# A change to a kernel

A Trainium2 kernel in raw Bass. Each change is traced through the code before it is run; then its result is given, and at the end why.

## The inputs

From the reference program:

~~~python
kernel_name = 'mk_adaln_ffn_d2_seqx_r4_a8d78d'
~~~

The reference program's inputs, by name, type and shape:

~~~text
x: float32 [8, 512, 256]
itok_B_0_3: int32 [8]
itok_B_0_8: int32 [8]
L0_cond_lora_A: float32 [4, 16, 256]
L0_cond_lora_B: float32 [4, 256, 16]
L0_cond_lang_embed: float32 [4, 256]
L0_ffn_clip_x: float32 [1]
L0_ffn_clip_down: float32 [1]
L0_ffn_w_gate: float32 [704, 256]
L0_ffn_w_up: float32 [704, 256]
L0_ffn_w_down: float32 [256, 704]
L1_cond_W1: float32 [10, 256, 64]
L1_cond_b1: float32 [10, 64]
L1_cond_W2: float32 [10, 64, 256]
L1_cond_b2: float32 [10, 256]
L1_cond_gamma: float32 [10, 256]
L1_cond_beta: float32 [10, 256]
L1_ffn_Wr: float32 [256, 9]
L1_ffn_Wg: float32 [9, 256, 704]
L1_ffn_Wu: float32 [9, 256, 704]
L1_ffn_Wd: float32 [9, 704, 256]
~~~

## The kernel

This version passes the check below. Parts that the changes do not touch are left out, as marked.

~~~python
from contextlib import ExitStack
import concourse.bass as bass
from concourse import mybir
P = 128
T = 4096
H = 256
I = 704
NB = 8
# ... lines 9 to 19 stand in the diff
ALU = mybir.AluOpType
# ... lines 21 to 23 left out
I32 = mybir.dt.int32
F16 = mybir.dt.float16
AX = mybir.AxisListType.X
# ... lines 27 to 31 left out
SLOT = 6 * H
SOLO = 5
LOW = 2 * 32 + 2 + P
AHEAD = 6
def build_program(nc, xT, id0, id1, low, clips, wg, wu, wd, W1, b1, W2, b2, gam, bet,
                  LT, Wr, Wg, Wu, Wd, out):
    ctx = ExitStack()
    with ctx:
        Xs = nc.dram_tensor("rows", (ROWS, PAY), F32, kind="Internal").ap()
        big = ctx.enter_context(nc.sbuf_tensor("big", [P, E * EW], F32))
        small = ctx.enter_context(nc.sbuf_tensor("small", [P, 14000], F32))
        ps = ctx.enter_context(nc.psum_tensor("ps", [P, 8, 512], F32))
# ... lines 44 to 46 left out
        def carve(base, at, shape, dt=F32):
            n = 1
            for s in shape:
                n *= s
            words = n if dt not in (BF16, F16) else (n + 1) // 2
            v = base[:, at[0]:at[0] + words]
            at[0] += words
            if dt != F32:
                v = v.bitcast(dt)
            if dt in (BF16, F16):
                v = v[:, 0:n]
            if len(shape) == 2:
                v = v.rearrange("p (a b) -> p a b", a=shape[0])
            if len(shape) == 3:
                v = v.rearrange("p (a b c) -> p a b c", a=shape[0], b=shape[1])
            return v
# ... lines 63 to 70 left out
        base = carve(small, a, [E])
# ... lines 72 to 74 left out
        first_silu = carve(small, a, [2])
# ... lines 76 to 82 stand in the diff
        ids = carve(small, a, [16], I32)
        cl = carve(small, a, [2])
        sig = carve(small, a, [2])
        sc = carve(small, a, [16])
# ... lines 87 to 95 left out
        padT = carve(small, a, [PAY])
# ... lines 97 to 102 left out
        perm = carve(small, a, [E + 1])
        permI = carve(small, a, [E], I32)
        io9 = carve(small, a, [E])
        xsc = carve(small, a, [8])
# ... lines 107 to 114 stand in the diff
        xin = carve(big, [3456], [NB, 2, 512])
        al = [1400]
        LA = carve(big, al, [NB, LOW])
# ... lines 118 to 133 left out
        hq = carve(big, a7, [2, 6, 256], BF16)
# ... lines 135 to 137 left out
        hT1 = carve(small, a, [2, 256])
# ... lines 139 to 142 left out
        rstd = [carve(small, a, [2, 2]) for _ in range(2)]
        pay_at = a[0]
        pay = [carve(small, a, [4, PAY]) for _ in range(4)]
        Lg, Eq, L2, pos = [carve(small, a, [4, E]) for _ in range(4)]
        ohF = carve(small, a, [8 * E])
        df = carve(small, a, [4])
# ... lines 149 to 157 stand in the diff
        TG = carve(small, a, [NB, P + 2 * EC])
        bWr = carve(small, a, [NB * E])
        W2G = carve(small, a, [NB * EC])
# ... lines 161 to 167 stand in the diff
        assert al[0] <= 1400
        a = [common]
        ag = [common]
        hTE = [carve(small, ag, [11, P], F16) for _ in range(2)]
# ... lines 172 to 178 left out
        U = [carve(small, a, [TILES]) for _ in range(3)]
        assert a[0] <= pay_at
        xs = [carve(small, a, [PAY]) for _ in range(5)]
        xh = [carve(small, a, [2, H], F16) for _ in range(2)]
        xsT = [carve(small, a, [4, P], F16) for _ in range(2)]
        hid = [carve(small, a, [I]) for _ in range(2)]
# ... lines 185 to 191 stand in the diff
        raw8 = carve(small, a, [SLOT])
        assert a[0] <= 14000, a
        eb = [3 * EW + 6 * SLOT]
        hTEe = [carve(big, eb, [11, P], F16) for _ in range(3)]
        xse = [carve(big, eb, [PAY]) for _ in range(5)]
        xhe = [carve(big, eb, [2, H], F16) for _ in range(2)]
        xsTe = [carve(big, eb, [4, P], F16) for _ in range(2)]
        hide = [carve(big, eb, [I]) for _ in range(2)]
# ... lines 200 to 206 stand in the diff
            return lambda t: (first if t < SOLO else later)[t % len(later)]
        hB = bigf[:, 0:8 * 3072].rearrange("p (b c n) -> p b c n", b=8, c=6)
        cT = bigf[:, 8 * 3072:8 * 3072 + 8192].rearrange("p (b c) -> p b c", b=8)
        stage = bigf[:, 8 * EW:8 * EW + 4352]
        stg = stage[:, 0:1536].rearrange("p (c n) -> p c n", c=6)
        stu = stage[:, 1536:3072].rearrange("p (c n) -> p c n", c=6)
# ... lines 213 to 227 stand in the diff
                self.e, self.seen, self.n = e, {}, {}
            def wait_ge(self, name, value):
                if value > self.seen.get(name, 0):
                    self.seen[name] = value
                    self.e.wait_ge(S[name], value)
            def up(self, name):
                self.n[name] = self.n.get(name, 0) + 1
                return self.n[name]
        POOL_ONES, POOL_NEG, POOL_PAD, POOL_ID, POOL_IDH, POOL_TG = 3, 6, 20, 21, 22, 25
# ... lines 237 to 241 left out
        def use(s, ring):
            return s // ring + 1
# ... lines 244 to 246 left out
        def batch(of, b):
            if 0 <= b < NB:
                of(b)
        def hq_after(s):
            return 2 * (s + 1) if s < EARLY else EARLY + s + 1
# ... lines 252 to 267 left out
        load_at = {t: t - 5 for t in range(SOLO + 2, TILES)}
# ... lines 269 to 277 left out
        def halves_out(n):
# ... lines 279 to 281 left out
            hi, lo = bigf[:, o:o + w], bigf[:, o + w:o + 2 * w]
# ... lines 283 to 303 left out
        def bc9(v, inner):
            return v.rearrange("p (a n) -> p a n", a=1).to_broadcast([P, E, E]) if inner else v.rearrange(
                "p (n a) -> p n a", a=1).to_broadcast([P, E, E])
        def turned(j, k):
            return ps[:, (2 if j == 2 else 6) + k, :].bitcast(BF16)
        psx = ps[:, 4, :].bitcast(F16)
        def gated_chunk(c0, n):
            return ps[:, 5 if c0 < 5 else 6 if c0 < 8 else 4, :].bitcast(F16)[:, P * ((c0 - 5) % 3 if c0 >= 5 else c0):][:, 0:P * n]
# ... lines 312 to 318 stand in the diff
        a72 = step9.rearrange("p (a n) -> p a n", a=1).to_broadcast([P, TILES, E])
# ... lines 320 to 326 stand in the diff
        @block.sync
        def _(e):
# ... lines 329 to 361 left out
            def store_x1(s):
                w.wait_ge("x1", s + 1)
# ... lines 364 to 378 stand in the diff
                if n < AHEAD:
# ... lines 380 to 388 stand in the diff
                if j < 2:
                    e.dma_start(v, (Wg, Wu)[j][x_].rearrange("a p n -> p (a n)")).then_inc(s, 16)
                else:
                    v3 = v.rearrange("p (c n) -> p c n", c=6)
# ... lines 393 to 414 stand in the diff
                w.wait_ge("dn", t - 2)
                if t >= SOLO:
                    w.wait_ge("oneof", 1)
                e.dma_start_transpose(out=hTE_(t), in_=hh_(t)).then_inc(S[f"hT{t % 3}"], 16)
            e.dma_start(ids[0:1, 0:8], id0).then_inc(S["ids"], 16)
            e.dma_start(ids[0:1, 8:16], id1).then_inc(S["ids"], 16)
# ... lines 421 to 428 left out
            e.dma_start(std, wd.rearrange("(c p) i -> p c i", p=P)).then_inc(S["wd"], 16)
# ... lines 430 to 432 left out
                load_xk(s)
# ... lines 434 to 461 stand in the diff
                        load_piece(n + 3)
                for n in pieces(t - 2):
                    if 3 * E - 3 <= n < 3 * E - 1:
# ... lines 465 to 473 stand in the diff
                    load_piece(3 * E - 3)
            w.wait_ge("add1", 16 * (TILES // 2))
            w.wait_ge("add0", 16 * (TILES // 2))
# ... lines 477 to 484 stand in the diff
            off = {}
# ... lines 486 to 492 left out
            def keep_busy(n, bank):
                for _ in range(n):
                    e.matmul(ps[:, bank, :], onesb, onesb.rearrange("p (a n) -> p a n", a=1).to_broadcast([P, 4, P]), start=True, stop=True)
# ... lines 496 to 504 left out
            def expand(b):
# ... lines 506 to 511 left out
                m.then_inc(S["pc"], 1)
            def across(sc_value):
                w.wait_ge("sc", sc_value)
                w.wait_ge("const", POOL_PAD)
                w.wait_ge("wev", 2)
                e.matmul(ps[:, 7, 0:P], onesf, spread, start=True, stop=True).then_inc(S["par"], 1)
# ... lines 518 to 523 stand in the diff
                    o = 9 * t if t < 4 else 64
                    for u in range(min(t + 1, 4)):
# ... lines 526 to 531 stand in the diff
                w.wait_ge("rg", RG_ALL)
                w.wait_ge("const", POOL_TG)
# ... lines 534 to 717 left out
            for b in range(NB + 1):
# ... lines 719 to 726 left out
                if b < NB:
                    keep_busy(3, 0)
                step(adapter_in, 2 * b + 1)
                step(logits_and_rows, 2 * b + 1)
# ... lines 731 to 737 stand in the diff
# ... lines 738 to 742 left out
            for t in range(TILES + 3):
# ... lines 744 to 749 left out
                if 3 <= t <= TILES:
# ... lines 751 to 756 stand in the diff
# ... lines 757 to 765 left out
        def _(e):
# ... lines 767 to 831 left out
            def piece_sum(n):
                w.wait_ge(*in_after(n))
                if n == 0:
                    w.wait_ge("hq", hq_after(ST - 1))
                if n >= 9:
                    w.wait_ge("lo", n - 2 if n >= 3 * E - 3 else AHEAD)
                e.activation(halves_out(n)[0], slot_in(n), ACT.Square, accum_out=col(wsum, n)).then_inc(S["hsum"], 1)
# ... lines 839 to 844 stand in the diff
                w.wait_ge(f"xs{t % 5}", 16 * use(t, 5))
                w.wait_ge("xp", t - 1)
                e.activation(xh_(t)[:, 0, :], xs_(t)[:, 0:H], ACT.Copy).then_inc(S["xhi"], 1)
            def silu(t):
                w.wait_ge("gate", t + 1)
# ... lines 850 to 960 left out
        def _(e):
            w = Once(e)
            placed = {}
            def quantise_w(j):
                st, sem, n, qb = ((stg, "wg", 6, qg), (stu, "wu", 6, qg), (std, "wd", 2, qd))[j]
# ... lines 966 to 990 left out
                e.tensor_reduce(sc[:, at_:at_ + 1], parts, AX, ALU.max).then_inc(S["sc"], 1)
                w.wait_ge("sc", w.up("sc"))
                w.wait_ge("const", POOL_ID)
                e.tensor_scalar(spread, ident, sc[:, at_:at_ + 1], None, ALU.mult).then_inc(S["sc"], 1)
                w.up("sc")
                w.wait_ge("par", n + 1)
                e.tensor_reduce(sc[:, at_ + 1:at_ + 2], ps[:, 7, 0:P], AX, ALU.max).then_inc(S["sc"], 1)
                w.wait_ge("sc", w.up("sc"))
                w.wait_ge("sig", 1)
                e.tensor_scalar(sc[:, at_:at_ + 1], sc[:, at_ + 1:at_ + 2], sig[:, n:n + 1], 1.0 / 127.0, ALU.mult, ALU.mult).then_inc(S["sc"], 1)
# ... lines 1001 to 1075 left out
                    e.tensor_scalar(hq[:, s % 2], hB_of(s), MAGIC + 127.0, MAGIC, ALU.min, ALU.subtract).then_inc(S["hq"], 1)
                    w.wait_ge("hq", 2 * s + 1)
                    e.tensor_scalar(hq[:, s % 2], hq[:, s % 2], -128.0, None, ALU.max).then_inc(S["hq"], 1)
                else:
                    w.wait_ge("hu", s - EARLY + 1)
                    e.tensor_scalar(hq[:, s % 2], hq[:, s % 2], 255.0, -128.0, ALU.min, ALU.add).then_inc(S["hq"], 1)
# ... lines 1082 to 1093 left out
                e.tensor_tensor(base, ps[:, 6, 192:201], base, ALU.add).then_inc(S["pos"], 1)
            def gain(s):
                b, r = s // 2, s % 2
                pv = pay[b % 4][:, 2 * r:2 * r + 2, :]
                o = 2 + 2 * r
                w.wait_ge("ad", s + 1)
                w.wait_ge("lgt", b)
                w.wait_ge("sq", s - 1)
# ... lines 1102 to 1109 stand in the diff
            def logits(b):
# ... lines 1111 to 1113 left out
                if b:
                    w.wait_ge("rt", placed["L2"])
# ... lines 1116 to 1120 left out
            def affine(s):
                b, r = s // 2, s % 2
                pv = pay[b % 4][:, 2 * r:2 * r + 2, :]
# ... lines 1124 to 1131 left out
                e.tensor_reduce(m1, Lg, AX, ALU.max).then_inc(S["rt"], 1)
                w.wait_ge("rt", w.up("rt"))
                e.tensor_tensor(Eq, Lg, bc(m1), ALU.is_equal).then_inc(S["rt"], 1)
                w.wait_ge("rt", w.up("rt"))
                e.tensor_tensor(Eq, Eq, D4, ALU.mult).then_inc(S["rt"], 1)
                w.wait_ge("rt", w.up("rt"))
                e.tensor_reduce(k1, Eq, AX, ALU.max).then_inc(S["rt"], 1)
                w.wait_ge("rt", w.up("rt"))
                e.tensor_tensor(oh1, D4, bc(k1), ALU.is_equal).then_inc(S["rt"], 1)
                w.wait_ge("rt", w.up("rt"))
                e.scalar_tensor_tensor(L2, oh1, -3.0e38, Lg, ALU.mult, ALU.add).then_inc(S["rt"], 1)
                placed["L2"] = w.up("rt")
                w.wait_ge("rt", placed["L2"])
                e.tensor_reduce(m2, L2, AX, ALU.max).then_inc(S["rt"], 1)
# ... lines 1146 to 1149 left out
                e.tensor_tensor(Eq, L2, bc(m2), ALU.is_equal).then_inc(S["rt"], 1)
                w.wait_ge("rt", w.up("rt"))
                e.tensor_tensor(Eq, Eq, D4, ALU.mult).then_inc(S["rt"], 1)
                w.wait_ge("rt", w.up("rt"))
                e.tensor_reduce(k2, Eq, AX, ALU.max).then_inc(S["rt"], 1)
                w.wait_ge("rt", w.up("rt"))
                e.tensor_tensor(oh2, D4, bc(k2), ALU.is_equal).then_inc(S["rt"], 1)
# ... lines 1157 to 1159 left out
            def payload(b):
                pv = pay[b % 4]
                w.wait_ge("ex", b + 1)
                e.tensor_scalar(ws, exd, 1.0, None, ALU.add).then_inc(S["rt"], 1)
                m_ws = w.up("rt")
                w.wait_ge("place", b + 1)
                e.tensor_tensor(poh.rearrange("p (k t n) -> p k t n", k=2, t=4), ohF.rearrange("p (k t n) -> p k t n", k=2, t=4),
                                pos.rearrange("p (a t) n -> p a t n", a=1).to_broadcast([P, 2, 4, E]), ALU.mult).then_inc(S["rt"], 1)
                m_poh = w.up("rt")
                w.wait_ge("rt", m_ws)
# ... lines 1170 to 1186 stand in the diff
                w.wait_ge("pm", w.up("pm"))
                e.scalar_tensor_tensor(key, key, 16.0, D4[:, 0, :], ALU.mult, ALU.add).then_inc(S["pm"], 1)
                w.wait_ge("pm", w.up("pm"))
                e.tensor_tensor(cmp9, bc9(key, True), bc9(key, False), ALU.is_gt).then_inc(S["pm"], 1)
                w.wait_ge("pm", w.up("pm"))
                e.tensor_reduce(key, cmp9, AX, ALU.add).then_inc(S["pm"], 1)
                w.wait_ge("pm", w.up("pm"))
                e.tensor_tensor(hot9, bc9(key, True), bc9(io9, False), ALU.is_equal).then_inc(S["pm"], 1)
                w.wait_ge("pm", w.up("pm"))
                e.tensor_tensor(cmp9, hot9, bc9(io9, True), ALU.mult).then_inc(S["pm"], 1)
                w.wait_ge("pm", w.up("pm"))
                e.tensor_reduce(perm[:, 0:E], cmp9, AX, ALU.add).then_inc(S["pm"], 1)
                w.wait_ge("pm", w.up("pm"))
                e.tensor_copy(permI, perm[:, 0:E]).then_inc(S["perm"], 1)
            def first_tiles():
                e.tensor_scalar(row5, perm[:, 0:1], float(REG), None, ALU.mult).then_inc(S["pm"], 1)
# ... lines 1203 to 1209 stand in the diff
                w.wait_ge("htopp", n + 1)
                e.tensor_scalar(un.bitcast(I32), top(n).bitcast(I32), 1, EXPO, ALU.logical_shift_right, ALU.bitwise_and).then_inc(S["hsc"], 1)
                w.wait_ge("hsc", w.up("hsc"))
                e.tensor_scalar(un, un, 2.0 ** -113, 2.0 ** 49, ALU.max, ALU.mult).then_inc(S["hsc"], 1)
                w.wait_ge("hsc", w.up("hsc"))
# ... lines 1215 to 1217 left out
                    e.tensor_scalar(col(wunx, n), un, xsc[:, 4:5], None, ALU.mult).then_inc(S["hsc"], 1)
                    w.up("hsc")
            def piece_lo(n, part):
                pw = PW[n % 3]
                hi, lo = halves_out(n)
# ... lines 1223 to 1234 left out
                e.scalar_tensor_tensor(U[j][:, t0:TILES], one_of[:, t0:TILES, k], src, U[j][:, t0:TILES], ALU.mult, ALU.add).then_inc(S["U"], 1)
            def table_counts():
                e.tensor_tensor(cnt, base, RB, ALU.subtract).then_inc(S["tb"], 1)
# ... lines 1238 to 1241 left out
                e.tensor_scalar(tmp, cnt, 1.0 / 128, 127.0 / 256, ALU.mult, ALU.add).then_inc(S["tb"], 1)
                w.wait_ge("tb", w.up("tb"))
                e.tensor_scalar(nt, tmp, MAGIC, MAGIC, ALU.add, ALU.subtract).then_inc(S["tb"], 1)
                m = w.up("tb")
                e.tensor_tensor(step9, perm[:, 1:E + 1], perm[:, 0:E], ALU.subtract).then_inc(S["tb"], 1)
                m_step = w.up("tb")
                w.wait_ge("tb", m)
                e.tensor_tensor(srt9, hot9, bc9(nt, True), ALU.mult).then_inc(S["tb"], 1)
                w.wait_ge("tb", w.up("tb"))
                e.tensor_reduce(nts, srt9, AX, ALU.add).then_inc(S["tb"], 1)
                m = w.up("tb")
                w.wait_ge("tb", m_step)
                e.tensor_scalar(step9, step9, float(REG), None, ALU.mult).then_inc(S["tb"], 1)
                m_step = w.up("tb")
                w.wait_ge("tb", m_step)
                e.scalar_tensor_tensor(step9, nts, -128.0, step9, ALU.mult, ALU.add).then_inc(S["tb"], 1)
                placed["step9"] = w.up("tb")
                e.tensor_tensor_scan(cum, one9, nts, 0.0, ALU.mult, ALU.add).then_inc(S["tb"], 1)
                placed["cum"] = w.up("tb")
            def table_rows():
                w.wait_ge("tb", placed["cum"])
                e.tensor_tensor(GE, i72, c72, ALU.is_ge).then_inc(S["tb"], 1)
                w.wait_ge("tb", w.up("tb"))
                w.wait_ge("tb", placed["step9"])
                e.tensor_tensor(GA, GE, a72, ALU.mult).then_inc(S["tb"], 1)
                w.wait_ge("tb", w.up("tb"))
                e.tensor_reduce(r72, GA, AX, ALU.add).then_inc(S["tb"], 1)
# ... lines 1269 to 1277 stand in the diff
                w.wait_ge("tb", w.up("tb"))
                e.tensor_scalar(d72[:, 0:1], e72[:, 0:1], float(E), None, ALU.is_equal)
                e.tensor_tensor(d72[:, 1:TILES], e72[:, 1:TILES], e72[:, 0:TILES - 1], ALU.subtract).then_inc(S["tb"], 1)
                w.wait_ge("tb", w.up("tb"))
                e.tensor_scalar(e72, e72, float(E - 1), float(2 * EW), ALU.min, ALU.mult).then_inc(S["tb"], 1)
                w.wait_ge("tb", w.up("tb"))
                e.tensor_copy(offI, e72).then_inc(S["offI"], 1)
                e.tensor_copy(turnI, d72).then_inc(S["turnI"], 1)
            def table_scales():
# ... lines 1287 to 1295 left out
                e.tensor_tensor(xh_(t)[:, 1, :], xs_(t)[:, 0:H], xh_(t)[:, 0, :], ALU.subtract).then_inc(S["xlo"], 1)
# ... lines 1297 to 1299 left out
                e.tensor_copy(xsT_(t), psx[:, 0:4 * P].rearrange("p (k n) -> p k n", k=4)).then_inc(S["xsT"], 1)
# ... lines 1301 to 1314 left out
                e.scalar_tensor_tensor(v, ps[:, 2:4, 0:352], factor(t, 1), v, ALU.mult, ALU.mult).then_inc(S["hid"], 1)
# ... lines 1316 to 1319 left out
                e.tensor_scalar(c[:, 1:2].bitcast(I32), c[:, 0:1].bitcast(I32), EXPO, None, ALU.bitwise_and).then_inc(S["hsc2"], 1)
                w.wait_ge("hsc2", 3 * t + 1)
                e.tensor_scalar(c[:, 1:2], c[:, 1:2], 2.0 ** -100, 2.0 ** -14, ALU.max, ALU.mult).then_inc(S["hsc2"], 1)
# ... lines 1323 to 1336 left out
                e.tensor_scalar(yw_(t), ps[:, down_bank(t), 0:H], wt_(t)[:, 3:4], factor(t, 2), ALU.mult, ALU.mult).then_inc(S["yw"], 1)
# ... lines 1338 to 1362 left out
            for n in range(6 * NB):
                b, c = divmod(n, 6)
                s = n % 4
# ... lines 1366 to 1373 stand in the diff
                if n >= 2 and (c == 4 if n + 1 > 6 * NB - 2 else c % 2):
# ... lines 1375 to 1383 left out
            for b in range(-1, NB):
# ... lines 1385 to 1396 left out
                batch(logits, b - 1)
                batch(first_choice, b - 1)
                step(clip_h, 2 * b + 2)
                batch(second_choice, b - 1)
                step(gain, 2 * b)
# ... lines 1402 to 1411 stand in the diff
            piece_scale(1)
# ... lines 1413 to 1417 left out
            affine(ST - 1)
            positions(last)
            payload(last)
# ... lines 1421 to 1431 stand in the diff
                if t == TILES:
# ... lines 1433 to 1451 left out
                    evac_gated(t - 2)
# ... lines 1453 to 1459 stand in the diff
        @block.gpsimd
        def _(e):
            w = Once(e)
            loose = dict(channel_multiplier=0, allow_small_or_imprecise_dtypes=True)
            def products(n):
# ... lines 1465 to 1500 stand in the diff
                if t >= SOLO:
                    w.wait_ge("turnI", 1)
                    w.wait_ge(f"add{t % 2}", 16 * use(t - 2, 2))
                    v = e.value_load(turnI[0:1, t:t + 1], min_val=0, max_val=E + 1)
                    with e.If_ne(e.to_reg(v), 0):
                        e.wait_ge(S[f"add{(t - 1) % 2}"], 16 * use(t - 1, 2))
# ... lines 1507 to 1519 stand in the diff
            e.memset(onesb, 1.0).then_inc(S["const"], 1)
            e.memset(onesf, 1.0).then_inc(S["const"], 1)
# ... lines 1522 to 1528 stand in the diff
            e.affine_select(out=tri, in_=tri, compare_op=ALU.is_ge, fill=1.0, base=0, pattern=[[-1, P]],
                            channel_multiplier=1).then_inc(S["const"], 1)
            e.iota(D4, [[0, 4], [-1, E]], base=E, **loose).then_inc(S["const"], 1)
            e.iota(RB, [[REG, E]], base=0, **loose).then_inc(S["const"], 1)
            e.iota(base, [[REG, E]], base=0, **loose).then_inc(S["const"], 1)
            e.iota(io9, [[1, E]], base=0, **loose).then_inc(S["const"], 1)
# ... lines 1535 to 1543 stand in the diff
            e.tensor_copy(TG[:, :, EC:EC + P], ident.rearrange("p (a n) -> p a n", a=1).to_broadcast([P, NB, P])).then_inc(S["const"], 1)
            e.memset(TG[:, :, E:EC], -1.0 / H).then_inc(S["const"], 1)
            e.memset(TG[:, :, EC + P + E:], -1.0 / H).then_inc(S["const"], 1)
            w.wait_ge("ids", 32)
            w.wait_ge("in0", 32)
            for b in range(NB):
                v = e.value_load(ids[0:1, 8 + b:9 + b], min_val=0, max_val=9)
# ... lines 1551 to 1567 stand in the diff
# ... lines 1568 to 1619 left out
    out = nc.dram_tensor("out_0", (4096 + 256, 256), mb.dt.float32, kind="ExternalOutput").ap()
# ... lines 1621 to 1624 left out
~~~

## The check

Each version is built for the chip and then run in the instruction-level simulator with its race detector on. The run must end, and the outputs must be finite and agree with the reference within bounds. A version can fail by a data race, a semaphore race, a deadlock, NaN or inf, wrong values, a read of memory that it has not written, or a refusal by the build. The simulator fills memory that was never written with NaN and refuses most reads of bytes that still belong to an earlier tile.

## Change 1, to the kernel above

~~~diff
--- before.py
+++ after.py
@@ -9,11 +9,12 @@
 E = 9
 REG = T + P
 TILES = T * 2 // P + E - 1
-DUMMY = E * REG
-SPARE = 8
-ROWS = DUMMY + SPARE * P
-PADS = 16 * (2 + SPARE)
-PAY = 260
+NONE = E * REG
+ROWS = T + P
+PADS = 16 * 3
+PAY = 259
+PAIRS = T * 2 // P
+PER_128 = 1.5 * 2.0 ** 30
 EC = E + 1
 EW = 4 * I + 6 * H
 MAGIC = 12582912.0
@@ -76,7 +77,7 @@
         first_exp = carve(small, a, [1])
         io72 = carve(small, a, [TILES])
         offI = carve(small, a, [TILES], I32)
-        rowI = carve(small, a, [TILES], I32)
+        IT = carve(small, a, [TILES], I32)
         turnI = carve(small, a, [TILES], I32)
         rowF = carve(small, a, [TILES])
         slotF = carve(small, a, [TILES])
@@ -107,8 +108,14 @@
         spread = carve(small, a, [P])
         identh = carve(small, a, [P], F16)
         row5 = carve(small, a, [1])
-        tok4 = carve(small, a, [4])
-        baseI = carve(small, a, [E], I32)
+        absent = carve(small, a, [1])
+        ioP = carve(small, a, [P])
+        value = carve(small, a, [PAIRS // 2])
+        q16 = carve(small, a, [PAIRS], F16)
+        r16 = carve(small, a, [TILES], F16)
+        pk = [carve(small, a, [8]) for _ in range(2)]
+        near, q128, slot8 = [carve(small, a, [8]) for _ in range(3)]
+        it5 = [carve(small, a, [SOLO]) for _ in range(4)]
         common = a[0] = a[0] + -a[0] % 8
         a = [common]
         a[0] += 2048
@@ -149,9 +156,7 @@
         exd = carve(small, a, [4])
         poh = carve(small, a, [8 * E])
         m1, k1, m2, k2, ws, rws = [carve(small, a, [4]) for _ in range(6)]
-        pk = carve(small, a, [8])
         OH = carve(small, a, [2, 36], BF16)
-        posI = [carve(small, a, [2, 4], I32) for _ in range(4)]
         cmp9, hot9 = [carve(small, a, [E, E]) for _ in range(2)]
         a[0] = max(a[0], stages_end)
         xk = carve(small, a, [2, 512])
@@ -161,7 +166,6 @@
         eps2 = carve(small, a, [2])
         gb = carve(small, a, [2, 32])
         assert a[0] <= 14000, a
-        padB = carve(big, [24000], [PAY])
         al = [0]
         GT, BW = [carve(big, al, [NB, 2, E]) for _ in range(2)]
         LTs = carve(big, al, [NB, 134])
@@ -185,7 +189,7 @@
         hh = [carve(small, a, [2 * I], F16) for _ in range(2)] + [carve(small, [wd_at], [2 * I], F16)]
         yw = [carve(small, a, [H]) for _ in range(3)]
         wt = [carve(small, a, [4]) for _ in range(9)]
-        tok = [carve(small, a, [1], I32) for _ in range(9)]
+        it72 = [carve(small, a, [TILES - SOLO]) for _ in range(4)]
         hc = [carve(small, a, [4]) for _ in range(4)]
         a[0] += -a[0] % 8
         hTE.append(carve(small, a, [11, P], F16))
@@ -200,7 +204,6 @@
         hhe = [carve(big, eb, [2 * I], F16) for _ in range(3)]
         yw_e = [carve(big, eb, [H]) for _ in range(3)]
         wte = [carve(big, eb, [4]) for _ in range(9)]
-        toke = [carve(big, eb, [1], I32) for _ in range(9)]
         hce = [carve(big, eb, [4]) for _ in range(4)]
         assert eb[0] <= 7 * EW + 1536
         def early(first, later):
@@ -213,15 +216,17 @@
         std = bigf[:, 32768:32768 + 1408].rearrange("p (c n) -> p c n", c=2)
         qg = stage[:, 3072:3072 + 768].bitcast(BF16).rearrange("p (c n) -> p c n", c=6)
         qd = stage[:, 0:704].bitcast(BF16).rearrange("p (c n) -> p c n", c=2)
+        lohot = carve(big, [8 * EW], [PAIRS, P], F16)
+        hot72 = carve(big, [2 * EW], [PAIRS, TILES], F16)
+        hot5 = carve(big, [2 * EW + PAIRS * TILES // 2], [48, SOLO], F16)
         stage_bf = stage[:, 0:768].bitcast(BF16)
-        names = ("const edge ids wg wu wr wd clip gb lt pad baseI par rgp xbp wt pt pc gu pd px hd ad rk htopp xp gate up dn "
+        names = ("const edge ids wg wu wr wd clip gb lt pad par rgp xbp wt pt pc gu pd px hd ad rk htopp xp gate up dn "
                  "gt tT cT wev sig xm sil ub w2g hy hu x1 relu sq bsc ex w2s hsum hhi xhi sg ha hhi2 "
                  "wq mx rg sc cs xb xq prod prodp hmx dg one hq x1T yl vpe g rstd aff lgt rt df oh place pos route "
-                 "pm perm first tb rowI slotF offI turnI oneof U hsc lo xlo xsT hid hsc2 hlo2 yw wc w "
-                 "pad0 pad1 add0 add1 xk0 xk1 xst0 xst1 xst2 par0 par1 par2 hT0 hT1 hT2 xs0 xs1 xs2 xs3 xs4 "
+                 "pm perm first tb slotF offI turnI oneof U hsc lo xlo xsT hid hsc2 hlo2 yw wc w "
+                 "pq lh hot slots ix it st0 st1 st2 st3 add0 add1 xk0 xk1 xst0 xst1 xst2 par0 par1 par2 hT0 hT1 hT2 xs0 xs1 xs2 xs3 xs4 "
                  "tgh tgl gvs gvv hl0 hl1 hl2 hl3").split()
         names += [f"in{b}" for b in range(NB)] + [f"hp{n}" for n in range(AHEAD)]
-        names += [f"sc{b}{t}" for b in range(4) for t in range(4)]
         S = {n: ctx.enter_context(nc.semaphore("s_" + n)) for n in names}
         class Once:
             def __init__(self, e):
@@ -312,7 +317,6 @@
         def down_bank(t):
             return {TILES - 2: 0, TILES - 1: 2}.get(t, 7)
         oh1, oh2 = [ohF[:, 36 * k:36 * k + 36].rearrange("p (t n) -> p t n", t=4) for k in range(2)]
-        posIf = [v.rearrange("p k t -> p (k t)") for v in posI]
         cnt, nt, cum, step9, one9, tmp, nts = tt9
         e72, r72, d72 = t72
         c72 = cum.rearrange("p (a n) -> p a n", a=1).to_broadcast([P, TILES, E])
@@ -320,7 +324,7 @@
         i72 = io72.rearrange("p (t a) -> p t a", a=1).to_broadcast([P, TILES, E])
         rest = slice(SOLO, TILES)
         xs_, xh_, xsT_, hid_, hh_, hTE_ = early(xse, xs), early(xhe, xh), early(xsTe, xsT), early(hide, hid), early(hhe, hh), early(hTEe, hTE)
-        yw_, wt_, tok_, hc_of = early(yw_e, yw), early(wte, wt), early(toke, tok), early(hce, hc)
+        yw_, wt_, hc_of = early(yw_e, yw), early(wte, wt), early(hce, hc)
         ST = 16
         last = NB - 1
         block = ctx.enter_context(nc.Block())
@@ -364,15 +368,10 @@
                 e.dma_start(out[256 * s:256 * s + 256, :].rearrange("(t p) n -> p t n", p=P),
                             x1[:, s % 3, :].rearrange("p (t n) -> p t n", t=2)).then_inc(S[f"xst{s % 3}"], 16)
             ranked = {}
-            def wait_scattered(b):
-                for t in range(4):
-                    w.wait_ge(f"sc{b % 4}{t}", 32 * use(b, 4))
-            def wait_rows():
-                w.wait_ge("pad", PADS)
-                w.wait_ge("pad0", 80)
-                w.wait_ge("pad1", 64)
-                for b in range(last - 3, last + 1):
-                    wait_scattered(b)
+            def store_rows(b):
+                w.wait_ge("route", b + 1)
+                w.wait_ge("aff", 2 * b + 2)
+                e.dma_start(Xs[512 * b:512 * b + 512, :].rearrange("(t p) n -> p t n", p=P), pay[b % 4]).then_inc(S[f"st{b % 4}"], 16)
             def load_piece(n):
                 k, j = divmod(n, 3)
                 w.wait_ge("perm", 1)
@@ -380,9 +379,11 @@
                     w.wait_ge("hq", hq_after(ST - 1))
                 elif k < E - 1:
                     w.wait_ge("lo", n - 2 if n >= AHEAD + 3 else 0)
+                    w.wait_ge("slots", 2)
                 else:
                     w.wait_ge("lo", n if j else 0)
-                    wait_rows()
+                    for b in range(last - 3, last + 1):
+                        w.wait_ge(f"st{b % 4}", 16 * use(b, 4))
                 if k not in ranked:
                     ranked[k] = e.value_load(permI[0:1, k:k + 1], min_val=0, max_val=E - 1)
                 x_, v, s = bass.ds(ranked[k], 1), slot_in(n), S[in_after(n)[0]]
@@ -393,22 +394,6 @@
                     e.dma_start(v3[:, 0:5, :], Wd[x_, 0:640].rearrange("a (c p) n -> p (a c) n", p=P)).then_inc(s, 16)
                     e.dma_start(v3[0:64, 5, :], Wd[x_, 640:704].rearrange("a p n -> p (a n)")).then_inc(s, 16)
                     e.dma_start(v3[64:128, 5, :], Wd[x_, 640:704].rearrange("a p n -> p (a n)")).then_inc(s, 16)
-            def load_rows(t):
-                if t < SOLO:
-                    w.wait_ge("first", 1)
-                    w.wait_ge("hq", hq_after(ST - 1))
-                    w.wait_ge("pd", ST)
-                    lb = 4 if t == 0 else 5
-                    for b in range(lb - 3, lb + 1):
-                        wait_scattered(b)
-                else:
-                    w.wait_ge("rowI", 1)
-                    wait_rows()
-                    if t >= SOLO + 5:
-                        w.wait_ge("xlo", t - 4)
-                        w.wait_ge("wc", 4 * (t - 4))
-                v = e.value_load(rowI[0:1, t:t + 1], min_val=0, max_val=ROWS - P)
-                e.dma_start(xs_(t), Xs[bass.ds(v, P), :]).then_inc(S[f"xs{t % 5}"], 16)
             def turn_hid(t):
                 w.wait_ge("hhi2", t + 1)
                 w.wait_ge("hlo2", t + 1)
@@ -434,28 +419,24 @@
             w.wait_ge("const", POOL_PAD)
             for k in range(2):
                 e.dma_start(out[T + P * k:T + P * k + P, :], padT[:, 0:H]).then_inc(S["pad"], 16)
-            for k in range(SPARE):
-                r = DUMMY + P * k
-                e.dma_start(Xs[r:r + P, :], (padT, padB)[k % 2]).then_inc(S["pad"], 16)
+            e.dma_start(Xs[T:T + P, :], padT).then_inc(S["pad"], 16)
             for i in range(2, ST):
                 load_xk(i)
                 if i >= 6 and i % 2 == 0:
                     load_l1(i // 2)
                 store_x1(i - 2)
+                if i % 2 == 0 and i >= 6:
+                    store_rows((i - 6) // 2)
+            store_rows(5)
             load_piece(0)
             load_piece(1)
             store_x1(ST - 2)
             store_x1(ST - 1)
             load_piece(2)
-            load_rows(0)
+            store_rows(6)
             load_piece(3)
-            for t in range(1, SOLO):
-                load_rows(t)
             load_piece(4)
-            w.wait_ge("baseI", 1)
-            for x in range(E):
-                v = e.value_load(baseI[0:1, x:x + 1], min_val=0, max_val=DUMMY - P)
-                e.dma_start(Xs[bass.ds(v, P), :], padT).then_inc(S[f"pad{x % 2}"], 16)
+            store_rows(last)
             for t in range(TILES + 3):
                 for n in pieces(t - 3):
                     if AHEAD <= n and n + 3 < 3 * E - 3:
@@ -465,9 +446,6 @@
                         load_piece(n + 1)
                 if 0 <= t - 1 < TILES - BY_PE:
                     turn_hid(t - 1)
-                for u in range(SOLO, TILES):
-                    if load_at[u] == t:
-                        load_rows(u)
                 if 2 <= t <= SOLO:
                     load_piece(t + 3)
                 if t == SOLO:
@@ -477,8 +455,6 @@
             for s in range(ST - 3, ST):
                 w.wait_ge(f"xst{s % 3}", 16 * use(s, 3))
             w.wait_ge("pad", PADS)
-            w.wait_ge("pad0", 80)
-            w.wait_ge("pad1", 64)
         @block.tensor
         def _(e):
             w = Once(e)
@@ -518,6 +494,8 @@
             def rank(b):
                 oh = OH[:, b % 2, :]
                 w.wait_ge("pos", b)
+                if b == last:
+                    w.wait_ge("it", 1)
                 w.wait_ge("xb", XB_UN)
                 w.wait_ge("oh", b + 1)
                 for t in range(5):
@@ -526,6 +504,21 @@
                         m = e.matmul(ps[:, 6, 128 + o:128 + o + 9], tri if u == t else onesb, oh[:, 9 * u:9 * u + 9],
                                      start=(u == 0), stop=(u == min(t, 3)))
                 m.then_inc(S["rk"], 1)
+            def slots_first():
+                w.wait_ge("hot", 1)
+                w.wait_ge("lh", 6)
+                w.wait_ge("pos", NB - 1)
+                for i in range(48):
+                    m = e.matmul(ps[:, 6, 256:256 + SOLO], lohot[:, i, :], hot5[:, i, :], start=(i == 0), stop=(i == 47))
+                m.then_inc(S["slots"], 1)
+            def slots_rest():
+                w.wait_ge("lh", NB)
+                w.wait_ge("pos", NB)
+                for k in range(2):
+                    w.wait_ge("hot", k + 2)
+                    for i in range(32 * k, 32 * k + 32):
+                        m = e.matmul(ps[:, 6, 256:256 + TILES - SOLO], lohot[:, i, :], hot72[:, i, SOLO:TILES], start=(i == 0), stop=(i == PAIRS - 1))
+                m.then_inc(S["slots"], 1)
             def logits_and_rows(s):
                 b = s // 2
                 w.wait_ge("sq", s - 1)
@@ -731,7 +724,7 @@
                 step(adapter_out, 2 * b)
             keep_busy(12, 0)
             piece_top(0)
-            keep_busy(6, 0)
+            slots_first()
             piece_top(1)
             keep_busy(10, 0)
             rank(last)
@@ -751,6 +744,8 @@
                     down(t - 3)
                 if 0 < t < TILES:
                     proj(t, 1)
+                if t == 1:
+                    slots_rest()
                 if t == TILES - 1:
                     turn_gated_hi(TILES - 2)
                     turn_gated_lo(TILES - 2)
@@ -839,6 +834,8 @@
                 w.wait_ge("hsum", 2 * n + 1)
                 e.activation(col(wsb, n), col(wsum, n), ACT.Copy).then_inc(S["hsum"], 1)
             def piece_hi(n):
+                if n >= 6:
+                    w.wait_ge("slots", 2)
                 w.wait_ge("hsc", sc_after(n))
                 e.activation(halves_out(n)[0], slot_in(n), ACT.Copy, scale=col(wsc, n)).then_inc(S["hhi"], 1)
             def x_hi(t):
@@ -1102,8 +1099,7 @@
                 e.tensor_copy(yl[:, r, :, :], ps[:, o:o + 2, P:P + EC]).then_inc(S["yl"], 1)
                 w.wait_ge("yl", s + 1)
                 w.wait_ge(f"par{b % 3}", 96 * use(b, 3))
-                for t in range(4):
-                    w.wait_ge(f"sc{b % 4}{t}", 32 * (b // 4))
+                w.wait_ge(f"st{b % 4}", 16 * (b // 4))
                 for t in range(2):
                     m = e.scalar_tensor_tensor(halves(pv[:, t, 0:H]), psC(s, t), yl[:, r, t, E:EC], halves(gS[:, b % 3, :]), ALU.add, ALU.mult)
                 m.then_inc(S["g"], 1)
@@ -1170,17 +1166,41 @@
                 e.reciprocal(rws, ws).then_inc(S["rt"], 1)
                 m_rws = w.up("rt")
                 w.wait_ge("rt", m_poh)
-                e.tensor_reduce(pk, poh.rearrange("p (a n) -> p a n", n=E), AX, ALU.add).then_inc(S["rt"], 1)
+                w.wait_ge("pq", 4 * b - 4)
+                e.tensor_reduce(pk[b % 2], poh.rearrange("p (a n) -> p a n", n=E), AX, ALU.add).then_inc(S["rt"], 1)
                 m_pk = w.up("rt")
                 w.wait_ge("rt", m_rws)
-                for t in range(4):
-                    w.wait_ge(f"sc{b % 4}{t}", 32 * (b // 4))
+                w.wait_ge(f"st{b % 4}", 16 * (b // 4))
                 e.tensor_tensor(pv[:, :, 257], exd, rws, ALU.mult)
-                e.tensor_scalar(pv[:, :, 259].bitcast(I32), tok4, float(4 * P * b), None, ALU.add)
+                e.tensor_copy(pv[:, :, 256], rws)
                 w.wait_ge("rt", m_pk)
-                e.tensor_copy(posIf[b % 4], pk)
-                e.tensor_copy(pv[:, :, 256], rws)
-                e.tensor_copy(pv[:, :, 258], pk[:, 0:4]).then_inc(S["route"], 1)
+                e.tensor_copy(pv[:, :, 258], pk[b % 2][:, 0:4]).then_inc(S["route"], 1)
+            def same_tile(out_, q_, r_, m, n):
+                e.tensor_tensor(out_, q_.rearrange("p (i a) -> p i a", a=1).to_broadcast([P, m, n]),
+                                r_.rearrange("p (a t) -> p a t", a=1).to_broadcast([P, m, n]), ALU.is_equal).then_inc(S["hot"], 1)
+            def hot_first():
+                w.wait_ge("first", 1)
+                w.wait_ge("lh", 6)
+                same_tile(hot5, q16[:, 0:48], r16[:, 0:SOLO], 48, SOLO)
+            def hot_rest():
+                w.wait_ge("slotF", 1)
+                w.wait_ge("lh", NB)
+                for k in range(2):
+                    same_tile(hot72[:, 32 * k:32 * k + 32, :], q16[:, 32 * k:32 * k + 32], r16, 32, TILES)
+            def rest_rows():
+                token_rows(2, SOLO, TILES - SOLO, it72)
+            def token_rows(k, at_, n, tmp):
+                v, low_, none_, both = tmp
+                w.wait_ge("slots", k)
+                w.wait_ge("const", POOL_PAD)
+                e.tensor_copy(v, ps[:, 6, 256:256 + n]).then_inc(S["ix"], 1)
+                w.wait_ge("ix", w.up("ix"))
+                e.scalar_tensor_tensor(low_, v, 0.0, v, ALU.is_gt, ALU.subtract)
+                e.tensor_scalar(none_, v, 0.0, absent, ALU.is_equal, ALU.mult).then_inc(S["ix"], 1)
+                w.wait_ge("ix", w.up("ix"))
+                e.tensor_tensor(both, none_, low_, ALU.subtract).then_inc(S["ix"], 1)
+                w.wait_ge("ix", w.up("ix"))
+                e.tensor_scalar(IT[:, at_:at_ + n], both, float(T // 2), None, ALU.add).then_inc(S["it"], 1)
             def order_experts():
                 w.wait_ge("pos", 6)
                 e.tensor_tensor(key, base, RB, ALU.subtract).then_inc(S["pm"], 1)
@@ -1203,7 +1223,7 @@
                 w.wait_ge("pm", w.up("pm"))
                 e.tensor_scalar(rowF[:, 0:SOLO], io72[:, 0:SOLO], 128.0, row5, ALU.mult, ALU.add).then_inc(S["pm"], 1)
                 w.wait_ge("pm", w.up("pm"))
-                e.tensor_copy(rowI[:, 0:SOLO], rowF[:, 0:SOLO])
+                e.tensor_scalar(r16[:, 0:SOLO], rowF[:, 0:SOLO], 1.0 / 128, None, ALU.mult)
                 e.tensor_scalar(slotF[:, 0:SOLO], rowF[:, 0:SOLO], pcol, None, ALU.add).then_inc(S["first"], 1)
             def piece_scale(n):
                 un = col(wun, n)
@@ -1269,9 +1289,9 @@
                 w.wait_ge("tb", w.up("tb"))
                 e.scalar_tensor_tensor(r72, io72, 128.0, r72, ALU.mult, ALU.add).then_inc(S["tb"], 1)
                 w.wait_ge("tb", w.up("tb"))
-                e.tensor_scalar(rowF[:, rest], r72[:, rest], row5, float(ROWS - P), ALU.add, ALU.min).then_inc(S["tb"], 1)
+                e.tensor_scalar(rowF[:, rest], r72[:, rest], row5, float(NONE), ALU.add, ALU.min).then_inc(S["tb"], 1)
                 w.wait_ge("tb", w.up("tb"))
-                e.tensor_copy(rowI[:, rest], rowF[:, rest]).then_inc(S["rowI"], 1)
+                e.tensor_scalar(r16[:, rest], rowF[:, rest], 1.0 / 128, None, ALU.mult)
                 e.tensor_scalar(slotF[:, rest], rowF[:, rest], pcol, None, ALU.add).then_inc(S["slotF"], 1)
             def table_experts():
                 e.tensor_reduce(e72, GE, AX, ALU.add).then_inc(S["tb"], 1)
@@ -1366,8 +1386,6 @@
                 if n % 2:
                     w.wait_ge("sil", n + 1)
                     w.wait_ge("gu", n + 1)
-                    if b == last:
-                        w.wait_ge("pad", PADS)
                     e.scalar_tensor_tensor(hB[:, b, c, :], ps[:, 4 + s, :], cs[:, 1, c:c + 1], sgb[:, s, :], ALU.mult, ALU.mult).then_inc(S["prod"], 1)
                 if c == 0 and b + 1 < NB:
                     clip_x(b + 1)
@@ -1402,10 +1420,12 @@
             affine(ST - 3)
             gain(ST - 1)
             positions(last - 1)
+            hot_first()
             variance(last)
             payload(last - 1)
             affine(2 * last - 2)
             piece_scale(0)
+            token_rows(1, 0, SOLO, it5)
             logits(last)
             first_choice(last)
             second_choice(last)
@@ -1421,11 +1441,10 @@
             affine(ST - 2)
             piece_scale(2)
             w.wait_ge("pos", NB)
-            e.tensor_copy(baseI, base).then_inc(S["baseI"], 1)
             piece_lo(2, (0, 1))
             w.wait_ge("route", NB)
             w.wait_ge("ad", ST)
-            chunks = (table_counts, table_rows, table_experts, table_scales)
+            chunks = ((table_counts, table_rows, hot_rest), (rest_rows, table_experts), (table_scales,))
             for t in range(TILES + 3):
                 if 0 <= t - 1 < TILES:
                     times(t - 1)
@@ -1453,7 +1472,8 @@
                 for n in pieces(t - 1):
                     piece_scale(n)
                 if t < len(chunks):
-                    chunks[t]()
+                    for part in chunks[t]:
+                        part()
                 for n in range(3, 3 * E):
                     if max(begin[n] + 1, len(chunks) - 1) == t:
                         unscale(n)
@@ -1465,36 +1485,56 @@
                 b, c = divmod(n, 6)
                 w.wait_ge("ub", n // 2 + 1)
                 w.wait_ge("sil", n + 1)
-                if b == last:
-                    w.wait_ge("pad", PADS)
                 e.tensor_tensor(hB[:, b, c, :], ub[:, (n // 2) % 2, :], sgb[:, n % 4, :], ALU.mult).then_inc(S["prodp"], 1)
             def power(b):
                 w.wait_ge("vpe", b + 1)
                 w.wait_ge("aff", 2 * b - 2)
                 w.wait_ge("lgt", b - 1)
                 e.tensor_tensor(rstd[b % 2], vpe, mhalf, ALU.pow).then_inc(S["rstd"], 1)
-            def scatter(b, half):
+            def slot_hot(b):
                 w.wait_ge("route", b + 1)
-                w.wait_ge("aff", 2 * b + 2 - half)
-                for t in range(2 * half, 2 * half + 2):
-                    for k in range(2):
-                        e.indirect_dma_start(out=Xs[:, :], out_offset=bass.IndirectOffsetOnAxis(ap=posI[b % 4][:, k, t:t + 1], axis=0),
-                                             in_=pay[b % 4][:, t, :], in_offset=None).then_inc(S[f"sc{b % 4}{t}"], 16)
+                w.wait_ge("const", POOL_PAD)
+                w.wait_ge("lh", b)
+                e.tensor_scalar(near, pk[b % 2], -63.5, PER_128, ALU.add, ALU.add).then_inc(S["pq"], 1)
+                w.wait_ge("pq", 4 * b + 1)
+                e.tensor_scalar(q128, near, PER_128, None, ALU.subtract).then_inc(S["pq"], 1)
+                w.wait_ge("pq", 4 * b + 2)
+                e.tensor_scalar(q16[:, 8 * b:8 * b + 8], q128, 1.0 / 128, None, ALU.mult).then_inc(S["pq"], 1)
+                e.tensor_tensor(slot8, pk[b % 2], q128, ALU.subtract).then_inc(S["pq"], 1)
+                w.wait_ge("pq", 4 * b + 4)
+                for i in range(8):
+                    m = e.tensor_scalar(lohot[:, 8 * b + i, :], ioP, slot8[:, i:i + 1], value[:, 4 * b + i % 4:4 * b + i % 4 + 1], ALU.is_equal, ALU.mult)
+                m.then_inc(S["lh"], 1)
+            def gather(t):
+                if t < SOLO:
+                    w.wait_ge("first", 1)
+                    w.wait_ge("it", 1)
+                    w.wait_ge("hq", hq_after(ST - 1))
+                    w.wait_ge("pd", ST)
+                    for b in range(2, 6):
+                        w.wait_ge(f"st{b % 4}", 16 * use(b, 4))
+                else:
+                    w.wait_ge("it", 2)
+                    for b in range(4, NB):
+                        w.wait_ge(f"st{b % 4}", 16 * use(b, 4))
+                    if t >= SOLO + 5:
+                        w.wait_ge("xlo", t - 4)
+                        w.wait_ge("wc", 3 * (t - 4))
+                w.wait_ge("pad", PADS)
+                e.indirect_dma_start(out=xs_(t), out_offset=None, in_=Xs[0:512 * 6, :] if t < SOLO else Xs[:, :],
+                                     in_offset=bass.IndirectOffsetOnAxis(ap=IT[:, t:t + 1], axis=0)).then_inc(S[f"xs{t % 5}"], 16)
             def side(t):
                 x_, w_ = xs_(t), wt_(t)
                 w.wait_ge(f"xs{t % 5}", 16 * use(t, 5))
-                if t >= 9:
-                    w.wait_ge(f"add{(t - 9) % 2}", 16 * use(t - 9, 2))
-                e.tensor_copy(tok_(t), x_[:, 259:260].bitcast(I32)).then_inc(S["wc"], 1)
                 w.wait_ge("yw", t - 8)
                 w.wait_ge("first" if t < SOLO else "slotF", 1)
                 e.tensor_scalar(w_[:, 0:1], x_[:, 258:259], slotF[:, t:t + 1], 1.0, ALU.is_equal, ALU.subtract).then_inc(S["wc"], 1)
-                w.wait_ge("wc", 4 * t + 2)
+                w.wait_ge("wc", 3 * t + 1)
                 e.tensor_scalar(w_[:, 1:2], w_[:, 0:1], x_[:, 257:258], None, ALU.mult).then_inc(S["wc"], 1)
                 e.tensor_scalar(w_[:, 2:3], w_[:, 0:1], 1.0, x_[:, 256:257], ALU.add, ALU.mult).then_inc(S["wc"], 1)
             def weigh(t):
                 w_ = wt_(t)
-                w.wait_ge("wc", 4 * t + 4)
+                w.wait_ge("wc", 3 * t + 3)
                 w.wait_ge("hsc2", 3 * t + 3)
                 e.tensor_scalar(w_[:, 3:4], w_[:, 2:3], w_[:, 1:2], hc_of(t)[:, 1:2], ALU.subtract, ALU.mult).then_inc(S["w"], 1)
             def add_rows(t):
@@ -1507,13 +1547,10 @@
                 w.wait_ge("yw", t + 1)
                 for s in range(ST - 3, ST):
                     w.wait_ge(f"xst{s % 3}", 16 * use(s, 3))
-                if t >= SOLO:
-                    w.wait_ge("pad", PADS)
-                    w.wait_ge("pad0", 80)
-                    w.wait_ge("pad1", 64)
-                elif t >= 2:
+                w.wait_ge("pad", PADS)
+                if 2 <= t < SOLO:
                     w.wait_ge(f"add{t % 2}", 16 * use(t - 2, 2))
-                e.indirect_dma_start(out=out[:, :], out_offset=bass.IndirectOffsetOnAxis(ap=tok_(t), axis=0),
+                e.indirect_dma_start(out=out[:, :], out_offset=bass.IndirectOffsetOnAxis(ap=IT[:, t:t + 1], axis=0),
                                      in_=yw_(t), in_offset=None, compute_op=ALU.add).then_inc(S[f"add{t % 2}"], 16)
             e.memset(ident, 0.0).then_inc(S["const"], 1)
             e.memset(tri, 0.0).then_inc(S["const"], 1)
@@ -1522,7 +1559,7 @@
             e.memset(mhalf, -0.5).then_inc(S["const"], 1)
             e.memset(negm, 128.0 - MAGIC).then_inc(S["const"], 1)
             e.memset(padT, 0.0).then_inc(S["const"], 1)
-            e.memset(padB, 0.0).then_inc(S["const"], 1)
+            e.iota(ioP, [[1, P]], base=0, **loose).then_inc(S["const"], 1)
             w.wait_ge("const", 8)
             e.affine_select(out=ident, in_=ident, compare_op=ALU.not_equal, fill=1.0, base=0, pattern=[[-1, P]],
                             channel_multiplier=1).then_inc(S["const"], 1)
@@ -1535,9 +1572,10 @@
             e.memset(perm[:, E:E + 1], float(E)).then_inc(S["const"], 1)
             e.iota(io72, [[1, TILES]], base=0, **loose).then_inc(S["const"], 1)
             e.iota(pcol, [[0, 1]], base=0, channel_multiplier=1, allow_small_or_imprecise_dtypes=True).then_inc(S["const"], 1)
-            for k, v in enumerate((padT, padB)):
-                e.iota(v[:, 259:260].bitcast(I32), [[0, 1]], base=T + P * k, channel_multiplier=1).then_inc(S["const"], 1)
-            e.iota(tok4, [[P, 4]], base=0, channel_multiplier=1, allow_small_or_imprecise_dtypes=True).then_inc(S["const"], 1)
+            for k in range(2):
+                e.iota(value[:, 16 * k:16 * k + 16], [[P, 16]], base=k - (1 - k) * T // 2, channel_multiplier=1,
+                       allow_small_or_imprecise_dtypes=True).then_inc(S["const"], 1)
+            e.iota(absent, [[0, 1]], base=T // 2, channel_multiplier=1, allow_small_or_imprecise_dtypes=True).then_inc(S["const"], 1)
             w.wait_ge("const", POOL_PAD)
             e.tensor_copy(identb, ident).then_inc(S["const"], 1)
             e.tensor_copy(identh, ident).then_inc(S["const"], 1)
@@ -1551,17 +1589,22 @@
                 e.dma_start(LTs[:, b:b + 1, :], LT[bass.ds(v, 1)].rearrange("a p k -> p a k")).then_inc(S["lt"], 16)
             for n in range(0, 6 * NB, 2):
                 products(n)
-            power(0)
-            for b in range(1, NB + 2):
-                batch(power, b)
-                if b >= 2:
-                    scatter(b - 2, 0)
-                    scatter(b - 2, 1)
+            for b in range(NB):
+                batch(slot_hot, b - 2)
+                power(b)
+            slot_hot(last - 1)
+            for t in range(SOLO):
+                gather(t)
+            slot_hot(last)
             side(0)
             side(1)
             for t in range(TILES + 3):
                 if 2 <= t < TILES + 2:
                     weigh(t - 2)
+                if t == 1:
+                    gather(SOLO)
+                if 1 <= t < TILES - 5:
+                    gather(t + 5)
                 if t >= 3:
                     add_rows(t - 3)
                 if t + 2 < TILES:
~~~

### Trace

1. Hunks in order.
 - Constants: `ROWS` becomes T + P, `PADS` 48, `PAY` 259; `NONE`, `PAIRS` and `PER_128` are new.
 - SBUF `small`: `IT` replaces `rowI`; `absent`, `ioP`, `value`, `q16`, `r16`, two `pk`, `near`, `q128`, `slot8`, `it5`, `it72` are added; `tok`, `tok4`, `posI`, `baseI`, `padB` go.
 - SBUF `big`: `lohot`, `hot72`, `hot5`. Semaphores `pq lh hot slots ix it st0..st3` replace `baseI` and the `sc`, `rowI` and `pad0/1` sets.
 - Sync: `store_rows` added; `load_rows` and the per-expert pad stores removed; `load_piece` waits `slots` 2.
 - Tensor: `slots_first` and `slots_rest` into bank 6, columns 256 up; `rank(last)` waits `it`.
 - Scalar: `piece_hi` waits `slots` for n >= 6.
 - Vector: `st` waits, `payload`, `hot_*`, `token_rows`, `r16`, three chunks instead of four.
 - Pool: `slot_hot`, `gather`, a three-step `side`, `add_rows` indexed by `IT`, changed constants.

2. Do the constant counts still match? Eight memsets/iotas precede `w.wait_ge("const", 8)`, with `ioP` in place of `padB`. Then ident 9, tri 10, D4 11, RB 12, base 13, io9 14, perm 15, io72 16, pcol 17, two `value` iotas 19, `absent` 20. `POOL_PAD` = 20 holds. `PADS` = 48 matches two stores to `out` and one to `Xs`.

3. Is the slot arithmetic exact? At 1.5 * 2^30 an fp32 step is 128, so adding -63.5 and `PER_128` rounds slot 300 (236.5) to 256; `slot8` = 44. Rows are multiples of 128 since REG = 4224 = 33 * 128; the quotient is at most 297, exact in fp16. `value` columns 0..15 hold token - 2048 (-2048..-1), and 16..31 hold token - 2047 (1..2048), never zero and exact in fp16. Decoding: v = -2048 gives low_ = 2048 and IT 0; v = 2048 gives low_ = -2047 and IT 4095; v = 0 gives `absent`, 2048 + p, so IT = 4096 + p. Column `4 * b + i % 4` agrees with the k-major `pk`. Values are right.

4. Are the first five gathers within their batches? They read `Xs[0:512 * 6, :]`. Six batches give 6144 pairs; the fullest of nine experts has at least 683, which covers 640. `st` waits for b = 2..5 are 16, 16, 32, 32. A later store cannot fill an earlier wait: `payload(6)` waits `st2` 16 before writing `pay[2]`, and store 6 needs `route` 7. No mixed count.

5. Can the `pk` ring be overwritten? `payload(b)` waits `pq` 4b - 4, four increments for each `slot_hot` through b - 2. At b = 7 that is 24, after `slot_hot(5)`. In `slot_hot`, `lh` b protects `slot8`, and `pq` 4b + 4 covers `q16`. Ordered.

6. Does Vector deadlock with Pool or Tensor? `hot_first` needs `lh` 6, and Pool's b = 7 trip runs `slot_hot(5)` before `power(7)`, whose `vpe` 8 comes from `variance(last)` after `hot_first`. `token_rows(1, ...)` needs `slots` 1, which Tensor issues after `piece_top(0)`; `piece_scale(0)` precedes it. `hot_rest` in chunk 0 needs `lh` 8, issued on Pool after gathers 0..4 with `it` 1 and `route` 8. `rest_rows` in chunk 1 needs `slots` 2, issued at Tensor's t = 1 after `proj(1, 1)`, whose banks `times(0)` frees before the chunk. No cycle in the printed lines.

7. Is bank 6 shared safely? `slots_first` waits `pos` 7; `rank(last)` waits `it` 1, so the columns at 256 have been read. `slots_rest` waits `pos` 8. By the Trainium skill's PSUM page the first matmul with `first_mm` clears bits over the whole bank, but each earlier group is finished and data stays. Later users of the bank in the tile loop follow gathers gated by `it` 2. Some bank uses are left out.

8. Do the `big` aliases hold? EW = 4352; `hot72` is words 8704..11008, `hot5` ends at 11128, `lohot` is 34816..38912 of 39168. Pieces below 6 write under 8704 or use inputs from 13056. Pieces from 6 load and write after `slots` 2; even the Square scratch follows its load. The placement of `a7` and of `it72` against `pay` depends on omitted carves, so nothing is concluded there.

9. Does the xs ring hold with three `wc` steps? Gather t waits `wc` 3(t - 4), meaning sides 0..t - 5 are done, and `xlo` t - 4. At t = 10: 18 and 6, the previous user being tile 5. Good.

10. What do the adds now target for tiles with no expert? TILES = 72, while real tiles number sum of ceil(count/128), between 64 and 72. With nine partly filled last tiles the sum is normally near 68, leaving several empty tiles. For them `rowF` is clamped to `NONE`, r16 = 297 matches no pair, v = 0, so every partition p has IT = 4096 + p. All empty tiles add into the same 128 rows of `out`. Formerly the spare rows alternated `padT` and `padB`, whose token words were T + p and T + P + p; that alternation left with the `Xs[r:r + P, :]` loop.

11. Does a wait order two neighbouring empty tiles? `add_rows(t)` waits `add{t % 2}` for t - 2, then waits for t - 1 only under `e.If_ne(e.to_reg(v), 0)` with v = `turnI[t]`. `d72` is `e72[t] - e72[t - 1]`, taken before the clamp. Take 68 real tiles: tile 68 has e72 = 9 against 8 or less for tile 67, so it waits. Tile 69 has 9 - 9 = 0 and waits only for tile 67; tile 70 only for tile 68. Tiles 68 and 69 are both accumulating DMAs on rows 4096..4223. `yw`, `xst` and `pad` waits say nothing about add 68. The Trainium skill's DMA page says that an accumulate reads its destination and writes later, that nothing holds the bytes between, and that two DMAs are not ordered by their queue.

12. Could partly filled real tiles hide or add to this? Only an expert's last tile has absent slots, and the next tile changes expert, so the turn wait orders that pair. Neighbouring real tiles of one expert hit distinct tokens. The unordered pair is confined to consecutive empty tiles.

13. Weighing: the arithmetic, counts and ring waits close. The empty-tile adds overlap with nothing ordering them whenever at least two tiles are empty, which counts split over nine experts make very likely. Their addends carry zero weight, so values would probably survive; the expected failure is a report on the DRAM rows of `out`. Doubt remains over how the detector treats indirect accumulates and over omitted layout lines.

Verdict before the run: it fails with a data race (chance of passing: 24 in 100).

### Result

The version failed with a data race.

~~~text
RaceCondition: Single-core race (core 0)
READ(out_0) without proper synchronization with prior op WRITE(out_0) that updates s_add1 to 544, but this READ only waited on s_add1 >= 528. Both are SDMA packets (numbered per (queue, engine) ring, over the whole run, in the order their producers registered them): prior is packet #147 on SWDGE queue 0 (qPoolDynamic) engine 0; current is packet #148 on SWDGE queue 0 (qPoolDynamic) engine 0: same ring (engine 0), but no packet from #147 up to (not including) #148 carries DMB, and a bit on the later packet itself orders nothing before it. Remedy: DMB on the earlier packet (or one between them)  [cut]
Prior Instruction I-24779 :  PL DMACopy out=[dt.float32@out_0_set:[[256, 4352], [1, 256]]] in=[dt.float32@small_set+10671:[[14000, 128], [1, 256]], dt.int32@small_set+722:[[14000, 128], [1, 1]], R[Pool_last_index_24777]] queue=qPoolDynamic mode=Copy oob_is_err=True cce_op=AluOpType.add single_packet=False ant_dge_precooked=False  update:S[s_add1]+=16
Current Instruction I-24800 :  PL DMACopy out=[dt.float32@out_0_set:[[256, 4352], [1, 256]]] in=[dt.float32@small_set+10927:[[14000, 128], [1, 256]], dt.int32@small_set+723:[[14000, 128], [1, 1]], R[Pool_last_index_24798]] queue=qPoolDynamic mode=Copy oob_is_err=True cce_op=AluOpType.add single_packet=False ant_dge_precooked=False  update:S[s_add0]+=16
~~~

## Trying a fix

Step 11 found this fault. Here s_add1 = 544 belongs to tile 67; tile 68, updating s_add0, waited only for 528, tile 65. Both are evidently empty. Empties start at 64 or later, so each t > PAIRS must wait for t - 1.

~~~diff
--- before.py
+++ after.py
@@ -1542,4 +1542,6 @@
                     w.wait_ge("turnI", 1)
                     w.wait_ge(f"add{t % 2}", 16 * use(t - 2, 2))
+                    if t > PAIRS:
+                        w.wait_ge(f"add{(t - 1) % 2}", 16 * use(t - 1, 2))
                     v = e.value_load(turnI[0:1, t:t + 1], min_val=0, max_val=E + 1)
                     with e.If_ne(e.to_reg(v), 0):
~~~

At least 64 tiles are real, so two neighbouring empty tiles first meet at t = 65. The new wait takes the full count of the add already issued for t - 1, so it cannot deadlock, and it puts 544 before tile 68's add. Earlier pairs with t >= SOLO keep their turn wait. The run had already reached tile 68, so little is left to hide a race; wrong values remain the main risk. Chance of passing: 88 in 100.

The patched version passed the check.

The run confirms that ordering the tail adds is enough in the simulator; the patched version was not run on a chip. It cures the fault but over-orders: "each t > PAIRS must wait for t - 1" is too broad, since neighbouring real tiles of one expert hit distinct tokens and need no wait. Their overlap past tile 64 is given up. Giving `absent` different rows by tile parity is another place to mend.

## Why change 1 failed

The deciding rule, from the message and the Trainium skill's DMA page: two accumulates into the same rows are not ordered by sharing a ring, and here nothing else made the later one wait for the earlier one's full count. Before the change the spare rows alternated `padT` and `padB`, whose token words were `T + P * k` plus the partition, so neighbouring empty tiles hit different `out` rows, and the t - 2 wait ordered the rest.

On a chip the overlap is real, but pad rows are zero, both weights come out 0 and every addend is zero, so a lost add changes no value (not run).

The trace in hindsight. The trace's forecast was right. Step 11 decided it, resting on step 10's shared rows. Step 1 has one slip that decides nothing: it lists `padB` under `small`, but the removed line carves it from `big`. Its 68 real tiles were an example; the message's pair suggests at most 67. The result settles the doubt about indirect accumulates: the detector does check them against each other. Steps 6, 7 and 8 lean on left-out bank users, `halves_out` and carves; the patched version passes with those lines unchanged, in the simulator only.

To carry over. When a change replaces per-slot padding targets by one computed default index, check which accumulating DMAs now share rows, and whether the wait that orders neighbours is skipped for any of those tiles.
